# A change to a kernel

A Trainium2 kernel in raw Bass. Each change is traced through the code before it is run; then its result is given, and at the end why.

## The inputs

From the reference program:

~~~python
kernel_name = 'mk_rec_standalone_d1_rec_r8_7b5d07'
_drawn_inputs = setup_inputs
def setup_inputs(seed: int=0):
    np.random.seed(seed)
    _w = jnp.asarray
    def _rec_inputs():
        import jax
        import jax.numpy as jnp
        _rk = jax.random.key(seed)
        r_padded_embeddings = -0.000161372 + 0.999968 * jax.random.normal(jax.random.fold_in(_rk, 1), (512, 200, 128), jnp.float32)
        r_lengths = jax.random.randint(jax.random.fold_in(_rk, 2), (512,), 1, 200, jnp.int32)
        return (r_padded_embeddings, r_lengths)
    r_padded_embeddings, r_lengths = _rec_inputs()
    def _L0_rec_setup():
        import jax, jax.numpy as jnp
        import numpy as np
        LN_EPS = 1e-05
        key = jax.random.key(seed)
        k1, k2, k3 = jax.random.split(key, 3)
        B, L, D = (512, 200, 128)
        padded_embeddings = jax.random.normal(k1, (B, L, D), dtype=jnp.float32)
        lengths = jnp.maximum(jax.random.randint(k2, (B,), 0, L), 1).astype(jnp.int64)
        w_att = jax.random.normal(k3, (D,), dtype=jnp.float32) * (1.0 / np.sqrt(D))
        b_att = jnp.zeros((1,), dtype=jnp.float32)
        ln_gamma = jnp.ones((D,), dtype=jnp.float32)
        ln_beta = jnp.zeros((D,), dtype=jnp.float32)
        return {'padded_embeddings': padded_embeddings, 'lengths': lengths, 'w_att': w_att, 'b_att': b_att, 'ln_gamma': ln_gamma, 'ln_beta': ln_beta}
    _L0_rec_all = _L0_rec_setup()
    _L0_rec_in = {k: v for k, v in _L0_rec_all.items() if k in ('w_att', 'b_att', 'ln_gamma', 'ln_beta')}
    del _L0_rec_all
    return {'r_padded_embeddings': r_padded_embeddings, 'r_lengths': r_lengths, 'L0_rec_w_att': _L0_rec_in['w_att'], 'L0_rec_b_att': _L0_rec_in['b_att'], 'L0_rec_ln_gamma': _L0_rec_in['ln_gamma'], 'L0_rec_ln_beta': _L0_rec_in['ln_beta']}
def setup_inputs(seed=0):
    import zlib
    import numpy as np
    out = dict(_drawn_inputs(seed))
    spreads = {'L0_rec_ln_gamma': (1.0, 0.2), 'L0_rec_ln_beta': (0.0, 0.1)}
    factors = {}
    for name, (base, spread) in spreads.items():
        noise = np.random.default_rng([zlib.crc32(name.encode()), seed]).standard_normal(out[name].shape)
        drawn = base * np.exp(spread * noise) if base else spread * noise
        out[name] = jnp.asarray(drawn.astype(out[name].dtype))
    for name, factor in factors.items():
        out[name] = (out[name] * factor).astype(out[name].dtype)
    return out
~~~

## The kernel

This version passes the check below. Lines that stand in the diff are not repeated here, as marked.

~~~python
from contextlib import ExitStack
import concourse.bass as bass
from concourse import mybir
ALU = mybir.AluOpType
ACT = mybir.ActivationFunctionType
AX_X = mybir.AxisListType.X
F32 = mybir.dt.float32
I32 = mybir.dt.int32
P = 128
LN_EPS = 1e-5
MASKED = -3.0e38
def attention_pool_layernorm(nc, x, lengths, w_att, b_att, ln_gamma, ln_beta, out):
    B, L, D = x.shape
    SEGS = 8
    ROWS = L // SEGS
    TB = P // SEGS
    TILES = B // TB
    PB = 2 * TB
# ... lines 19 to 27 stand in the diff
    with ExitStack() as ctx:
        def sb(name, shape, dt=F32):
            return ctx.enter_context(nc.sbuf_tensor(name, shape, dt))
        def psum(name, shape):
            return ctx.enter_context(nc.psum_tensor(name, shape, F32))
        def sem(name):
            return ctx.enter_context(nc.semaphore(name))
        xs = [sb(f"x_slot{s}", [P, ROWS, D]) for s in range(SLOTS)]
        w_rep = sb("w_rep", [P, D])
        gamma_rep = sb("gamma_rep", [P, D])
        beta_rep = sb("beta_rep", [P, D])
        b_rep = sb("b_rep", [P, 1])
        ident = sb("ident", [P, P])
        sel = sb("sel", [P, 3 * TB])
        fold = sb("fold", [P, PB])
        len_i = sb("len_i", [TILES, TB], I32)
        len_f = sb("len_f", [TILES, TB])
        len_off = sb("len_off", [TILES, TB])
        len_end = sb("len_end", [TILES, TB])
        len_exp = sb("len_exp", [TILES, TB, SEGS])
        len_p = sb("len_p", [P, TILES])
# ... lines 49 to 74 stand in the diff
        len_ps = psum("len_ps", [P, 512])
# ... lines 76 to 93 stand in the diff
        seg_max_turned = sem("seg_max_turned")
        batch_max_ready = sem("batch_max_ready")
        neg_max_spread = sem("neg_max_spread")
        neg_max_turned = sem("neg_max_turned")
# ... lines 98 to 127 stand in the diff
                    load(g, s)
            for g in range(ROUNDS):
                sp.wait_ge(result_ready, g + 1)
                sp.dma_start(out_rounds[g], result[:, g, :]).then_inc(out_written, 16)
# ... lines 132 to 145 stand in the diff
            pool.iota(pos[:, :], pattern=[[1, ROWS]], base=0, channel_multiplier=ROWS,
# ... lines 147 to 402 stand in the diff
    import numpy as _np
    import concourse.bacc as _bacc
    from concourse import mybir as _mybir
    from concourse.bass_utils import run_bass_kernel_spmd as _run
    nc = _bacc.Bacc("TRN2", target_bir_lowering=False, num_devices=1)
    arrays, args = {}, []
    for name in _INS:
        a = _np.ascontiguousarray(inputs[name])
        arrays[f"in_{name}_dram"] = a
        args.append(nc.dram_tensor(f"in_{name}_dram", a.shape, _mybir.dt.from_np(a.dtype), kind="ExternalInput").ap())
    B, _, D = inputs['r_padded_embeddings'].shape
    args.append(nc.dram_tensor("out_dram", (B, D), _mybir.dt.float32, kind="ExternalOutput").ap())
    attention_pool_layernorm(nc, *args)
    r = _run(nc, [arrays], core_ids=[0])
    return r.results[0]["out_dram"]
~~~

## The check

Each version is built for the chip and then run in the instruction-level simulator with its race detector on. The run must end, and the outputs must be finite and agree with the reference within bounds. A version can fail by a data race, a semaphore race, a deadlock, NaN or inf, wrong values, a read of memory that it has not written, or a refusal by the build. The simulator fills memory that was never written with NaN and refuses most reads of bytes that still belong to an earlier tile. The race detector takes semaphore waits and drains, with what follows from them, as order. Queue order serves between TensorE's matmuls and transposes, except in the row-tile case below; on another engine it does not order a compute instruction's write after an earlier compute instruction's read, whatever the distance. It also counts as data races, when nothing orders them, two engines on one PSUM bank and 32-partition quadrant, reads included; two matmuls from different row tiles of one tiling mode into one bank and quadrant; and two Pool instructions in which different Q7 cores both read or both write the same 16 partitions, the cores being counted from each operand's start partition. A wait on an engine's compute instruction covers its earlier compute instructions. Most reads of SBUF or PSUM bytes last written under another tensor's name are refused, padding included.

## Change 1, to the kernel above

~~~diff
--- before.py
+++ after.py
@@ -19,9 +19,10 @@
     GROUPS = P // PB
     SLOTS = 2 * GROUPS
     ROUNDS = TILES // SLOTS
-    DVE_ROWS = 17
-    POOL_ROWS = ROWS - DVE_ROWS
-    assert L % SEGS == 0 and D == P and PB == 32 and TILES % SLOTS == 0
+    BUFS = 4
+    POOL_ROWS = 9
+    HALF = ROWS // 2
+    assert L % SEGS == 0 and D == P and PB == 32 and TILES % SLOTS == 0 and SLOTS % BUFS == 0
     x_tiles = x.rearrange("(t b) (s j) d -> t (b s) (j d)", b=TB, s=SEGS)
     out_rounds = out.rearrange("(g p) d -> g p d", p=P)
     len_tiles = lengths.rearrange("(t b) -> t b", b=TB)
@@ -49,26 +50,24 @@
         pos = sb("pos", [P, ROWS])
         is_pad = sb("is_pad", [P, TILES, ROWS])
         penalty = sb("penalty", [P, TILES, ROWS])
-        dve_prods = sb("dve_prods", [P, 2, DVE_ROWS, D])
-        prods = sb("prods", [P, 2, POOL_ROWS, D])
-        scores = sb("scores", [P, 2, 2, ROWS])
-        masked = sb("masked", [P, 2, 2, ROWS])
-        seg_max = sb("seg_max", [P, 2, 2])
-        batch_max = sb("batch_max", [2, 2, TB])
-        neg_max_exp = sb("neg_max_exp", [2, 2, TB, SEGS])
-        neg_max = sb("neg_max", [P, 2, 2])
-        probs = sb("probs", [P, 2, 2, ROWS])
-        seg_sum = sb("seg_sum", [P, 2, 2])
-        weights = sb("weights", [P, 2, 2, ROWS, PB])
+        dve_prods = sb("dve_prods", [P, 2, ROWS - POOL_ROWS, D])
+        pool_prods = sb("pool_prods", [P, 2, POOL_ROWS, D])
+        scores = sb("scores", [P, BUFS, ROWS])
+        masked = sb("masked", [P, BUFS, ROWS])
+        seg_max = sb("seg_max", [P, BUFS])
+        batch_max = sb("batch_max", [1, BUFS, TB])
+        neg_max_exp = sb("neg_max_exp", [1, BUFS, TB, SEGS])
+        neg_max = sb("neg_max", [P, BUFS])
+        probs = sb("probs", [P, BUFS, ROWS])
+        seg_sum = sb("seg_sum", [P, BUFS])
+        weights = sb("weights", [P, BUFS, ROWS, PB])
         partial = sb("partial", [P, 2, D])
-        inv_sum = sb("inv_sum", [P, 1])
-        pooled = sb("pooled", [P, ROUNDS, D])
+        raw = sb("raw", [P, ROUNDS, D + 1])
         stats = sb("stats", [P, ROUNDS, 6])
         mean_var = sb("mean_var", [P, ROUNDS, 2])
-        var_eps = sb("var_eps", [P, ROUNDS])
+        eps_z2 = sb("eps_z2", [P, ROUNDS])
         std = sb("std", [P, ROUNDS])
         rstd = sb("rstd", [P, ROUNDS])
-        normed = sb("normed", [P, ROUNDS, D])
         scaled = sb("scaled", [P, ROUNDS, D])
         result = sb("result", [P, ROUNDS, D])
         w_ps = psum("w_ps", [P, 512])
@@ -76,18 +75,22 @@
         seg_max_ps = psum("seg_max_ps", [P, 512])
         neg_max_ps = psum("neg_max_ps", [P, 512])
         partial_ps = [psum(f"partial_ps{k}", [P, 512]) for k in range(2)]
-        pooled_ps = psum("pooled_ps", [P, 512])
-        consts_landed = sem("consts_landed")
-        x_landed = [sem(f"x_landed{s}") for s in range(SLOTS)]
-        tiles_summed = sem("tiles_summed")
-        sel_step = sem("sel_step")
+        raw_ps = psum("raw_ps", [P, 512])
+        w_landed = sem("w_landed")
+        len_landed = sem("len_landed")
+        b_landed = sem("b_landed")
+        gamma_landed = sem("gamma_landed")
+        beta_landed = sem("beta_landed")
+        select_step = sem("select_step")
         consts_made = sem("consts_made")
-        setup_dve = sem("setup_dve")
+        weights_zeroed = sem("weights_zeroed")
+        setup_step = sem("setup_step")
         len_exp_ready = sem("len_exp_ready")
         len_p_ready = sem("len_p_ready")
         w_ps_ready = sem("w_ps_ready")
+        x_landed = [sem(f"x_landed{s}") for s in range(SLOTS)]
+        dve_scores = sem("dve_scores")
         prods_ready = sem("prods_ready")
-        dve_scores = sem("dve_scores")
         act_scores = sem("act_scores")
         masked_ready = sem("masked_ready")
         seg_max_ready = sem("seg_max_ready")
@@ -98,30 +101,40 @@
         neg_max_ready = sem("neg_max_ready")
         probs_ready = sem("probs_ready")
         weights_ready = sem("weights_ready")
+        tiles_summed = sem("tiles_summed")
         partial_copied = sem("partial_copied")
-        pooled_summed = sem("pooled_summed")
-        pooled_read = sem("pooled_read")
-        inv_ready = sem("inv_ready")
-        pooled_ready = sem("pooled_ready")
+        raw_summed = sem("raw_summed")
+        raw_copied = sem("raw_copied")
         stats_ready = sem("stats_ready")
-        mean_ready = sem("mean_ready")
-        var_ready = sem("var_ready")
+        mean_var_ready = sem("mean_var_ready")
+        eps_z2_ready = sem("eps_z2_ready")
         std_ready = sem("std_ready")
         rstd_ready = sem("rstd_ready")
-        normed_ready = sem("normed_ready")
         scaled_ready = sem("scaled_ready")
         result_ready = sem("result_ready")
         out_written = sem("out_written")
         def row_vector(v):
             return v.rearrange("(o d) -> o d", o=1)
+        def each_step(step, eng):
+            for s in range(SLOTS):
+                step(0, s, lambda back, s=s: (s - back, s - back) if s >= back else None)
+            with eng.Fori(1, ROUNDS) as g:
+                for s in range(SLOTS):
+                    step(g, s, lambda back, g=g, s=s: (SLOTS * g + s - back, (s - back) % SLOTS))
+        LAST = TILES - 1
         block = ctx.enter_context(nc.Block())
         @block.sync
         def _(sp):
             def load(g, s):
                 sp.dma_start(xs[s][:, :, :].rearrange("p j d -> p (j d)"),
                              x_tiles[g * SLOTS + s]).then_inc(x_landed[s], 16)
+            sp.dma_start(w_rep[:, :], row_vector(w_att).broadcast_to([P, D])).then_inc(w_landed, 16)
+            sp.dma_start(len_i[:, :], len_tiles).then_inc(len_landed, 16)
+            sp.dma_start(b_rep[:, :], row_vector(b_att).broadcast_to([P, 1])).then_inc(b_landed, 16)
             for s in range(SLOTS):
                 load(0, s)
+            sp.dma_start(gamma_rep[:, :], row_vector(ln_gamma).broadcast_to([P, D])).then_inc(gamma_landed, 16)
+            sp.dma_start(beta_rep[:, :], row_vector(ln_beta).broadcast_to([P, D])).then_inc(beta_landed, 16)
             with sp.Fori(1, ROUNDS) as g:
                 for s in range(SLOTS):
                     sp.wait_ge(tiles_summed, (g - 1) * SLOTS + s + 1)
@@ -132,14 +145,14 @@
             sp.wait_ge(out_written, 16 * ROUNDS)
         @block.gpsimd
         def _(pool):
-            pool.memset(ident[:, :], 1.0).then_inc(sel_step, 1)
-            pool.memset(sel[:, :], 1.0).then_inc(sel_step, 1)
-            pool.wait_ge(sel_step, 2)
+            pool.memset(ident[:, :], 1.0).then_inc(select_step, 1)
+            pool.memset(sel[:, :], 1.0).then_inc(select_step, 1)
+            pool.wait_ge(select_step, 2)
             pool.affine_select(out=ident[:, :], in_=ident[:, :], compare_op=ALU.is_equal, fill=0.0, base=0,
                                pattern=[[-1, P]], channel_multiplier=1).then_inc(consts_made, 1)
             pool.affine_select(out=sel[:, :], in_=sel[:, :], compare_op=ALU.is_ge, fill=0.0, base=SEGS * TB,
-                               pattern=[[-SEGS, 3 * TB]], channel_multiplier=1).then_inc(sel_step, 1)
-            pool.wait_ge(sel_step, 3)
+                               pattern=[[-SEGS, 3 * TB]], channel_multiplier=1).then_inc(select_step, 1)
+            pool.wait_ge(select_step, 3)
             pool.affine_select(out=sel[:, :], in_=sel[:, :], compare_op=ALU.is_ge, fill=0.0,
                                base=SEGS - 1 - SEGS * TB,
                                pattern=[[SEGS, 3 * TB]], channel_multiplier=-1).then_inc(consts_made, 1)
@@ -147,256 +160,240 @@
                       allow_small_or_imprecise_dtypes=True).then_inc(consts_made, 1)
             pool.iota(len_off[:, :], pattern=[[L, TB]], base=0, channel_multiplier=0,
                       allow_small_or_imprecise_dtypes=True).then_inc(consts_made, 1)
-            pool.memset(weights[:, :, :, :, :].rearrange("p a b j c -> p (a b j c)"), 0.0).then_inc(consts_made, 1)
-            def multiply(g, i, k, first):
-                s = 2 * i + k
+            pool.memset(weights[:, :, :, :].rearrange("p b j c -> p (b j c)"), 0.0).then_inc(weights_zeroed, 1)
+            pool.wait_ge(consts_made, 4)
+            pool.wait_ge(weights_zeroed, 1)
+            pool.wait_ge(w_landed, 16)
+            def multiply(g, s, two_back):
                 pool.wait_ge(x_landed[s], 16 * (g + 1))
-                if s == 0 and first:
-                    pool.wait_ge(consts_landed, 80)
-                if s >= 2 or not first:
-                    pool.wait_ge(act_scores, SLOTS * g + s - 1)
-                pool.tensor_tensor(prods[:, k, :, :], xs[s][:, DVE_ROWS:ROWS, :],
+                if two_back:
+                    pool.wait_ge(act_scores, two_back[0] + 1)
+                pool.tensor_tensor(pool_prods[:, s % 2, :, :], xs[s][:, 0:POOL_ROWS, :],
                                    w_rep[:, :].unsqueeze(1).to_broadcast([P, POOL_ROWS, D]),
                                    ALU.mult).then_inc(prods_ready, 1)
-            def spread(n, par, first):
-                if first:
-                    pool.wait_ge(consts_made, 5)
-                pool.wait_ge(probs_ready, n + 1)
-                for k in range(2):
-                    pool.tensor_tensor(
-                        weights[:, par, k, :, k * TB:(k + 1) * TB],
-                        probs[:, par, k, :].unsqueeze(2).to_broadcast([P, ROWS, TB]),
-                        sel[:, TB:2 * TB].unsqueeze(1).to_broadcast([P, ROWS, TB]),
-                        ALU.mult).then_inc(weights_ready, 1)
-            def round_(g, first):
-                for i in range(GROUPS):
-                    multiply(g, i, 0, first)
-                    multiply(g, i, 1, first)
-                    if i > 0 or not first:
-                        n = GROUPS * g + i - 1
-                        if i >= 3 or not first:
-                            pool.wait_ge(tiles_summed, 2 * (n - 1))
-                        spread(n, (i - 1) % 2, first)
-            round_(0, True)
-            with pool.Fori(1, ROUNDS) as g:
-                round_(g, False)
-            pool.wait_ge(tiles_summed, 2 * (GROUPS * ROUNDS - 2))
-            spread(GROUPS * ROUNDS - 1, 1, False)
+            def spread(t, s, reused):
+                b, half = s % BUFS, s % 2
+                pool.wait_ge(probs_ready, t + 1)
+                if reused:
+                    pool.wait_ge(tiles_summed, t - BUFS + 1)
+                pool.tensor_tensor(
+                    weights[:, b, :, half * TB:(half + 1) * TB],
+                    probs[:, b, :].unsqueeze(2).to_broadcast([P, ROWS, TB]),
+                    sel[:, TB:2 * TB].unsqueeze(1).to_broadcast([P, ROWS, TB]),
+                    ALU.mult).then_inc(weights_ready, 1)
+            def step(g, s, back):
+                multiply(g, s, back(2))
+                if back(2):
+                    spread(*back(2), reused=back(2 + BUFS) is not None)
+            each_step(step, pool)
+            for t in (LAST - 1, LAST):
+                spread(t, t % SLOTS, True)
         @block.scalar
         def _(act):
-            act.dma_start(w_rep[:, :], row_vector(w_att).broadcast_to([P, D])).then_inc(consts_landed, 16)
-            act.dma_start(len_i[:, :], len_tiles).then_inc(consts_landed, 16)
-            act.dma_start(b_rep[:, :], row_vector(b_att).broadcast_to([P, 1])).then_inc(consts_landed, 16)
-            act.dma_start(gamma_rep[:, :], row_vector(ln_gamma).broadcast_to([P, D])).then_inc(consts_landed, 16)
-            act.dma_start(beta_rep[:, :], row_vector(ln_beta).broadcast_to([P, D])).then_inc(consts_landed, 16)
-            act.wait_ge(consts_landed, 80)
+            act.wait_ge(w_landed, 16)
             act.copy(w_ps[:, 0:D], w_rep[:, :]).then_inc(w_ps_ready, 1)
-            def sum_rows(g, i, k, first, lo, hi):
-                s = 2 * i + k
-                if lo == 0:
-                    act.wait_ge(prods_ready, SLOTS * g + s + 1)
-                    if k == 0 and (i >= 2 or not first):
-                        act.wait_ge(masked_ready, GROUPS * g + i - 1)
-                for r in range(lo, hi):
-                    done = act.activation(prods[:, k, r, :], prods[:, k, r, :], ACT.Copy,
-                                          accum_out=scores[:, i % 2, k, DVE_ROWS + r:DVE_ROWS + r + 1])
-                    if r == POOL_ROWS - 1:
+            def sum_rows(s, lo, hi):
+                for j in range(lo, hi):
+                    done = act.activation(pool_prods[:, s % 2, j, :], pool_prods[:, s % 2, j, :], ACT.Copy,
+                                          accum_out=scores[:, s % BUFS, j:j + 1])
+                    if j == POOL_ROWS - 1:
                         done.then_inc(act_scores, 1)
-            def spread_max(n, par):
-                act.wait_ge(batch_max_ready, n + 1)
-                act.activation(neg_max_exp[:, par, :, :],
-                               batch_max[:, par, :].unsqueeze(2).to_broadcast([2, TB, SEGS]),
+            def spread_max(t, s):
+                b = s % BUFS
+                act.wait_ge(batch_max_ready, t + 1)
+                act.activation(neg_max_exp[:, b, :, :], batch_max[:, b, :].unsqueeze(2).to_broadcast([1, TB, SEGS]),
                                ACT.Copy, scale=-1.0).then_inc(neg_max_spread, 1)
-            def exponentials(n, par):
-                act.wait_ge(neg_max_turned, n + 1)
-                act.copy(neg_max[:, par, :], neg_max_ps[:, 0:2]).then_inc(neg_max_ready, 1)
-                act.wait_ge(neg_max_ready, n + 1)
-                for k in range(2):
-                    done = act.activation(probs[:, par, k, :], masked[:, par, k, :], ACT.Exp,
-                                          bias=neg_max[:, par, k:k + 1], accum_out=seg_sum[:, par, k:k + 1])
-                done.then_inc(probs_ready, 1)
-            def copy_partial(n, par):
-                act.wait_ge(tiles_summed, 2 * n + 2)
+            def exponentials(t, s):
+                b = s % BUFS
+                act.wait_ge(neg_max_turned, t + 1)
+                act.copy(neg_max[:, b:b + 1], neg_max_ps[:, 0:1]).then_inc(neg_max_ready, 1)
+                act.wait_ge(neg_max_ready, t + 1)
+                act.activation(probs[:, b, :], masked[:, b, :], ACT.Exp, bias=neg_max[:, b:b + 1],
+                               accum_out=seg_sum[:, b:b + 1]).then_inc(probs_ready, 1)
+            def copy_partial(t, s):
+                par = (s // 2) % 2
+                act.wait_ge(tiles_summed, t + 2)
                 act.copy(partial[:, par, :], partial_ps[par][:, 0:D]).then_inc(partial_copied, 1)
-            half = POOL_ROWS // 2
-            def round_(g, first):
-                for i in range(GROUPS):
-                    n = GROUPS * g + i
-                    before = i > 0 or not first
-                    if i >= 2 or not first:
-                        copy_partial(n - 2, i % 2)
-                    sum_rows(g, i, 0, first, 0, POOL_ROWS)
-                    sum_rows(g, i, 1, first, 0, half)
-                    if before:
-                        spread_max(n - 1, (i - 1) % 2)
-                    sum_rows(g, i, 1, first, half, POOL_ROWS)
-                    if before:
-                        exponentials(n - 1, (i - 1) % 2)
-            round_(0, True)
-            with act.Fori(1, ROUNDS) as g:
-                round_(g, False)
-            last = GROUPS * ROUNDS - 1
-            copy_partial(last - 1, 0)
-            spread_max(last, 1)
-            exponentials(last, 1)
-            for g in range(ROUNDS):
-                if g == ROUNDS - 1:
-                    copy_partial(last, 1)
-                act.wait_ge(var_ready, g + 1)
-                act.activation(std[:, g:g + 1], var_eps[:, g:g + 1], ACT.Sqrt).then_inc(std_ready, 1)
+            def step(g, s, back):
+                act.wait_ge(prods_ready, SLOTS * g + s + 1)
+                if back(BUFS):
+                    act.wait_ge(masked_ready, back(BUFS)[0] + 1)
+                sum_rows(s, 0, 2)
+                if back(1):
+                    spread_max(*back(1))
+                sum_rows(s, 2, 5)
+                if back(1):
+                    exponentials(*back(1))
+                sum_rows(s, 5, POOL_ROWS)
+                if s % 2 == 0 and back(4):
+                    copy_partial(*back(4))
+            each_step(step, act)
+            spread_max(LAST, LAST % SLOTS)
+            exponentials(LAST, LAST % SLOTS)
+            copy_partial(LAST - 3, (LAST - 3) % SLOTS)
+            def deviation(g, z):
+                act.activation(eps_z2[:, g:g + 1], z, ACT.Square, scale=LN_EPS ** 0.5).then_inc(eps_z2_ready, 1)
+                act.wait_ge(eps_z2_ready, g + 1)
+                act.wait_ge(mean_var_ready, g + 1)
+                act.activation(std[:, g:g + 1], mean_var[:, g, 1:2], ACT.Sqrt,
+                               bias=eps_z2[:, g:g + 1]).then_inc(std_ready, 1)
+            act.wait_ge(raw_copied, ROUNDS - 1)
+            for g in range(ROUNDS - 1):
+                deviation(g, raw[:, g, D:D + 1])
+            copy_partial(LAST - 1, (LAST - 1) % SLOTS)
+            act.wait_ge(raw_summed, TILES // 2)
+            deviation(ROUNDS - 1, raw_ps[:, D:D + 1])
         @block.tensor
         def _(pe):
-            pe.wait_ge(consts_made, 5)
+            pe.wait_ge(consts_made, 4)
             pe.wait_ge(len_exp_ready, 1)
             pe.matmul(len_ps[:, 0:TILES], len_exp[:, :, :].rearrange("t b s -> t (b s)"),
                       ident[0:TILES, 0:TILES], start=True, stop=True).then_inc(len_p_ready, 1)
-            def pair(g, i, first):
-                n = GROUPS * g + i
-                par = i % 2
-                pe.wait_ge(seg_max_ready, n + 1)
-                pe.matmul(seg_max_ps[0:2, 0:P], seg_max[:, par, :], ident[:, :],
+            def turn_max(t, s):
+                pe.wait_ge(seg_max_ready, t + 1)
+                pe.matmul(seg_max_ps[0:1, 0:P], seg_max[:, s % BUFS:s % BUFS + 1], ident[:, :],
                           start=True, stop=True).then_inc(seg_max_turned, 1)
-                pe.wait_ge(neg_max_spread, n + 1)
-                pe.matmul(neg_max_ps[:, 0:2], neg_max_exp[:, par, :, :].rearrange("t b s -> t (b s)"),
-                          ident[0:2, 0:2], start=True, stop=True).then_inc(neg_max_turned, 1)
-                for m in range(2 * ROWS):
-                    k, j = divmod(m, ROWS)
+            def turn_back(t, s):
+                pe.wait_ge(neg_max_spread, t + 1)
+                pe.matmul(neg_max_ps[:, 0:1], neg_max_exp[:, s % BUFS, :, :].rearrange("o b s -> o (b s)"),
+                          ident[0:1, 0:1], start=True, stop=True).then_inc(neg_max_turned, 1)
+            def weighted_sums(t, s, lo, hi):
+                if lo == 0:
+                    pe.wait_ge(weights_ready, t + 1)
+                for j in range(lo, hi):
+                    m = (s % 2) * ROWS + j
                     q = m % GROUPS
-                    if j == 0:
-                        pe.wait_ge(weights_ready, SLOTS * g + 2 * i + k + 1)
-                    done = pe.matmul(partial_ps[par][PB * q:PB * (q + 1), 0:D], weights[:, par, k, j, :],
-                                     xs[2 * i + k][:, j, :], start=(m < GROUPS), stop=(m >= 2 * ROWS - GROUPS))
+                    done = pe.matmul(partial_ps[(s // 2) % 2][PB * q:PB * (q + 1), 0:D], weights[:, s % BUFS, j, :],
+                                     xs[s][:, j, :], start=(m < GROUPS), stop=(m >= 2 * ROWS - GROUPS))
                     if j == ROWS - 1:
                         done.then_inc(tiles_summed, 1)
-                if i == 0 and not first:
-                    pe.wait_ge(pooled_read, g)
-                pe.wait_ge(partial_copied, n + 1)
+            def fold_groups(pair, s):
+                i, par, b = s // 2, (s // 2) % 2, s % BUFS
                 rows = slice(PB * i, PB * (i + 1))
-                pe.matmul(pooled_ps[rows, 0:D], fold[:, :], partial[:, par, :], start=True, stop=True)
-                pe.matmul(pooled_ps[rows, D:D + 1], sel[:, TB:3 * TB], seg_sum[:, par, 0:1],
-                          start=True, stop=False)
-                pe.matmul(pooled_ps[rows, D:D + 1], sel[:, 0:2 * TB], seg_sum[:, par, 1:2],
-                          start=False, stop=True).then_inc(pooled_summed, 1)
-            for i in range(GROUPS):
-                pair(0, i, True)
-            with pe.Fori(1, ROUNDS) as g:
-                for i in range(GROUPS):
-                    pair(g, i, False)
+                pe.wait_ge(partial_copied, pair + 1)
+                pe.matmul(raw_ps[rows, 0:D], fold[:, :], partial[:, par, :], start=True, stop=True)
+                pe.matmul(raw_ps[rows, D:D + 1], sel[:, TB:3 * TB], seg_sum[:, b:b + 1], start=True, stop=False)
+                pe.matmul(raw_ps[rows, D:D + 1], sel[:, 0:2 * TB], seg_sum[:, b + 1:b + 2],
+                          start=False, stop=True).then_inc(raw_summed, 1)
+            def step(g, s, back):
+                if back(3):
+                    weighted_sums(*back(3), HALF, ROWS)
+                if back(1):
+                    turn_max(*back(1))
+                    turn_back(*back(1))
+                if back(2):
+                    weighted_sums(*back(2), 0, HALF)
+                if s % 2 == 0 and back(4):
+                    if s == 4 and back(SLOTS):
+                        pe.wait_ge(raw_copied, g)
+                    fold_groups(GROUPS * g + s // 2 - 2, back(4)[1])
+            each_step(step, pe)
+            weighted_sums(LAST - 2, (LAST - 2) % SLOTS, HALF, ROWS)
+            weighted_sums(LAST - 1, (LAST - 1) % SLOTS, 0, HALF)
+            turn_max(LAST, LAST % SLOTS)
+            weighted_sums(LAST - 1, (LAST - 1) % SLOTS, HALF, ROWS)
+            turn_back(LAST, LAST % SLOTS)
+            fold_groups(TILES // 2 - 2, (LAST - 3) % SLOTS)
+            weighted_sums(LAST, LAST % SLOTS, 0, ROWS)
+            fold_groups(TILES // 2 - 1, (LAST - 1) % SLOTS)
         @block.vector
         def _(dve):
-            dve.wait_ge(consts_landed, 80)
-            dve.wait_ge(consts_made, 5)
-            dve.tensor_copy(len_f[:, :], len_i[:, :]).then_inc(setup_dve, 1)
+            dve.wait_ge(len_landed, 16)
+            dve.wait_ge(consts_made, 4)
+            dve.tensor_copy(len_f[:, :], len_i[:, :]).then_inc(setup_step, 1)
             dve.tensor_reduce(fold[:, :], ident[:, :].rearrange("p (q c) -> p c q", q=GROUPS), AX_X,
-                              ALU.add).then_inc(setup_dve, 1)
-            dve.wait_ge(setup_dve, 2)
-            dve.tensor_tensor(len_end[:, :], len_f[:, :], len_off[:, :], ALU.add).then_inc(setup_dve, 1)
-            dve.wait_ge(setup_dve, 3)
+                              ALU.add).then_inc(setup_step, 1)
+            dve.wait_ge(setup_step, 2)
+            dve.tensor_tensor(len_end[:, :], len_f[:, :], len_off[:, :], ALU.add).then_inc(setup_step, 1)
+            dve.wait_ge(setup_step, 3)
             dve.tensor_copy(len_exp[:, :, :],
                             len_end[:, :].unsqueeze(2).to_broadcast([TILES, TB, SEGS])).then_inc(len_exp_ready, 1)
             dve.wait_ge(len_p_ready, 1)
-            dve.tensor_copy(len_p[:, :], len_ps[:, 0:TILES]).then_inc(setup_dve, 1)
-            dve.wait_ge(setup_dve, 4)
+            dve.tensor_copy(len_p[:, :], len_ps[:, 0:TILES]).then_inc(setup_step, 1)
+            dve.wait_ge(setup_step, 4)
             dve.tensor_tensor(is_pad[:, :, :], pos[:, :].unsqueeze(1).to_broadcast([P, TILES, ROWS]),
                               len_p[:, :].unsqueeze(2).to_broadcast([P, TILES, ROWS]),
-                              ALU.is_ge).then_inc(setup_dve, 1)
-            dve.wait_ge(setup_dve, 5)
+                              ALU.is_ge).then_inc(setup_step, 1)
+            dve.wait_ge(setup_step, 5)
+            dve.wait_ge(b_landed, 16)
             dve.tensor_scalar(penalty[:, :, :], is_pad[:, :, :], MASKED, b_rep[:, 0:1],
-                              ALU.mult, ALU.add).then_inc(setup_dve, 1)
-            dve.wait_ge(setup_dve, 6)
+                              ALU.mult, ALU.add).then_inc(setup_step, 1)
+            dve.wait_ge(setup_step, 6)
             dve.wait_ge(w_ps_ready, 1)
-            def score_rows(g, i, k, lo, hi, first):
-                if lo == 0:
-                    dve.wait_ge(x_landed[2 * i + k], 16 * (g + 1))
-                    if i > 0 or not first:
-                        dve.wait_ge(dve_scores, SLOTS * g + 2 * i + k - 1)
+            def score_rows(s, lo, hi):
                 for j in range(lo, hi):
-                    done = dve.tensor_tensor_reduce(dve_prods[:, k, j, :], xs[2 * i + k][:, j, :], w_ps[:, 0:D],
-                                                    1.0, 0.0, ALU.mult, ALU.add,
-                                                    scores[:, i % 2, k, j:j + 1])
-                    if j == DVE_ROWS - 1:
+                    done = dve.tensor_tensor_reduce(dve_prods[:, s % 2, j - POOL_ROWS, :], xs[s][:, j, :],
+                                                    w_ps[:, 0:D], 1.0, 0.0, ALU.mult, ALU.add,
+                                                    scores[:, s % BUFS, j:j + 1])
+                    if j == ROWS - 1:
                         done.then_inc(dve_scores, 1)
-            def mask(g, i, n, par):
-                dve.wait_ge(dve_scores, 2 * n + 2)
-                dve.wait_ge(act_scores, 2 * n + 2)
-                t = SLOTS * g + 2 * i
-                dve.tensor_tensor(masked[:, par, :, :], scores[:, par, :, :], penalty[:, bass.ds(t, 2), :],
+            def mask(t, s):
+                b = s % BUFS
+                dve.wait_ge(dve_scores, t + 1)
+                dve.wait_ge(act_scores, t + 1)
+                dve.tensor_tensor(masked[:, b:b + 1, :], scores[:, b:b + 1, :], penalty[:, bass.ds(t, 1), :],
                                   ALU.add).then_inc(masked_ready, 1)
-            def segment_max(n, par):
-                dve.wait_ge(masked_ready, n + 1)
-                dve.tensor_reduce(seg_max[:, par, :], masked[:, par, :, :], AX_X, ALU.max).then_inc(seg_max_ready, 1)
-            def across_segments(n, par):
-                dve.wait_ge(seg_max_turned, n + 1)
-                dve.tensor_reduce(batch_max[:, par, :],
-                                  seg_max_ps[0:2, 0:P].rearrange("t (b s) -> t b s", s=SEGS),
+            def segment_max(t, s):
+                b = s % BUFS
+                dve.wait_ge(masked_ready, t + 1)
+                dve.tensor_reduce(seg_max[:, b:b + 1], masked[:, b, :], AX_X, ALU.max).then_inc(seg_max_ready, 1)
+            def across_segments(t, s):
+                dve.wait_ge(seg_max_turned, t + 1)
+                dve.tensor_reduce(batch_max[:, s % BUFS, :],
+                                  seg_max_ps[0:1, 0:P].rearrange("o (b s) -> o b s", s=SEGS),
                                   AX_X, ALU.max).then_inc(batch_max_ready, 1)
-            def invert_sums(g):
-                dve.wait_ge(pooled_summed, GROUPS * (g + 1))
-                dve.reciprocal(inv_sum[:, :], pooled_ps[:, D:D + 1]).then_inc(inv_ready, 1)
-            def divide(g):
-                dve.wait_ge(inv_ready, g + 1)
-                dve.tensor_scalar(pooled[:, bass.ds(g, 1), :].rearrange("p o d -> p (o d)"),
-                                  pooled_ps[:, 0:D], inv_sum[:, 0:1], None,
-                                  ALU.mult).then_inc(pooled_read, 1)
+            def step(g, s, back):
+                dve.wait_ge(x_landed[s], 16 * (g + 1))
+                if back(2):
+                    dve.wait_ge(dve_scores, back(2)[0] + 1)
+                lo = POOL_ROWS
+                score_rows(s, lo, lo + 6)
+                if back(1):
+                    mask(*back(1))
+                score_rows(s, lo + 6, lo + 8)
+                if back(1):
+                    segment_max(*back(1))
+                score_rows(s, lo + 8, lo + 12)
+                if back(1):
+                    across_segments(*back(1))
+                score_rows(s, lo + 12, ROWS)
+                if s == 3 and back(SLOTS):
+                    dve.wait_ge(raw_summed, GROUPS * g)
+                    dve.bn_stats(stats[:, bass.ds(g - 1, 1), :].rearrange("p o d -> p (o d)"),
+                                 raw_ps[:, 0:D]).then_inc(stats_ready, 1)
+                    dve.tensor_copy(raw[:, bass.ds(g - 1, 1), :].rearrange("p o d -> p (o d)"),
+                                    raw_ps[:, 0:D + 1]).then_inc(raw_copied, 1)
+            each_step(step, dve)
+            mask(LAST, LAST % SLOTS)
+            segment_max(LAST, LAST % SLOTS)
+            across_segments(LAST, LAST % SLOTS)
             def moments(g):
-                dve.wait_ge(pooled_read, g + 1)
-                dve.bn_stats(stats[:, bass.ds(g, 1), :].rearrange("p o d -> p (o d)"),
-                             pooled[:, bass.ds(g, 1), :].rearrange("p o d -> p (o d)")).then_inc(stats_ready, 1)
-            def round_(g, first):
-                for i in range(GROUPS):
-                    before = i > 0 or not first
-                    n = GROUPS * g + i - 1
-                    par = (i - 1) % 2
-                    score_rows(g, i, 0, 0, 8, first)
-                    if before:
-                        if i > 0:
-                            mask(g, i - 1, n, par)
-                        else:
-                            mask(g - 1, GROUPS - 1, n, par)
-                    score_rows(g, i, 0, 8, 10, first)
-                    if before:
-                        segment_max(n, par)
-                    score_rows(g, i, 0, 10, DVE_ROWS, first)
-                    if before:
-                        across_segments(n, par)
-                    score_rows(g, i, 1, 0, DVE_ROWS, first)
-                    if i == 1 and not first:
-                        invert_sums(g - 1)
-                    if i == 1 and not first:
-                        divide(g - 1)
-                        moments(g - 1)
-            round_(0, True)
-            with dve.Fori(1, ROUNDS) as g:
-                round_(g, False)
-            last = GROUPS * ROUNDS - 1
-            mask(ROUNDS - 1, GROUPS - 1, last, 1)
-            segment_max(last, 1)
-            across_segments(last, 1)
-            def variance(g):
                 dve.wait_ge(stats_ready, g + 1)
-                dve.bn_aggr(mean_var[:, g, :], stats[:, g, :]).then_inc(mean_ready, 1)
-                dve.wait_ge(mean_ready, g + 1)
-                dve.tensor_scalar(var_eps[:, g:g + 1], mean_var[:, g, 1:2], LN_EPS, None,
-                                  ALU.add).then_inc(var_ready, 1)
+                dve.bn_aggr(mean_var[:, g, :], stats[:, g, :]).then_inc(mean_var_ready, 1)
+            def centre(g, r):
+                dve.wait_ge(mean_var_ready, g + 1)
+                dve.scalar_tensor_tensor(scaled[:, g, :], r, mean_var[:, g, 0:1], gamma_rep[:, :],
+                                         ALU.subtract, ALU.mult).then_inc(scaled_ready, 1)
             def normalise(g):
                 dve.wait_ge(std_ready, g + 1)
                 dve.reciprocal(rstd[:, g:g + 1], std[:, g:g + 1]).then_inc(rstd_ready, 1)
                 dve.wait_ge(rstd_ready, g + 1)
-                dve.tensor_scalar(normed[:, g, :], pooled[:, g, :], mean_var[:, g, 0:1], rstd[:, g:g + 1],
-                                  ALU.subtract, ALU.mult).then_inc(normed_ready, 1)
-                dve.wait_ge(normed_ready, g + 1)
-                dve.tensor_tensor(scaled[:, g, :], normed[:, g, :], gamma_rep[:, :], ALU.mult).then_inc(scaled_ready, 1)
                 dve.wait_ge(scaled_ready, g + 1)
-                dve.tensor_tensor(result[:, g, :], scaled[:, g, :], beta_rep[:, :], ALU.add).then_inc(result_ready, 1)
+                dve.scalar_tensor_tensor(result[:, g, :], scaled[:, g, :], rstd[:, g:g + 1], beta_rep[:, :],
+                                         ALU.mult, ALU.add).then_inc(result_ready, 1)
+            dve.wait_ge(gamma_landed, 16)
+            dve.wait_ge(beta_landed, 16)
+            dve.wait_ge(raw_copied, ROUNDS - 1)
             for g in range(ROUNDS - 1):
-                variance(g)
+                moments(g)
+                centre(g, raw[:, g, 0:D])
             for g in range(ROUNDS - 1):
                 normalise(g)
             g = ROUNDS - 1
-            invert_sums(g)
-            divide(g)
+            dve.wait_ge(raw_summed, TILES // 2)
+            dve.bn_stats(stats[:, g, :], raw_ps[:, 0:D]).then_inc(stats_ready, 1)
             moments(g)
-            variance(g)
+            centre(g, raw_ps[:, 0:D])
             normalise(g)
 _INS = ['r_padded_embeddings', 'r_lengths', 'L0_rec_w_att', 'L0_rec_b_att', 'L0_rec_ln_gamma', 'L0_rec_ln_beta']
 def kernel(**inputs):
~~~

### Trace

1. The hunks, in order.
- Constants: `BUFS = 4`, `POOL_ROWS = 9`, `HALF = 12`. With L=200: ROWS=25, TB=16, TILES=32, PB=32, GROUPS=4, SLOTS=8, ROUNDS=4, LAST=31.
- SBUF: per-tile buffers indexed `s % BUFS`; new `raw` [128,4,129], `eps_z2`, `pool_prods`.
- PSUM and semaphores: `pooled_ps` becomes `raw_ps`; one semaphore per constant DMA; `weights_zeroed`, `raw_summed`, `raw_copied`, `eps_z2_ready`.
- `each_step`: `back(k)` gives (t−k, slot), or None in round 0 when s<k.
- SP: the constant DMAs move here from ScalarE.
- Pool: `multiply(t)`, then `spread(t−2)`.
- ScalarE: per tile `sum_rows`, `spread_max(t−1)`, `exponentials(t−1)`, `copy_partial(t−4)`; new `deviation` tail reading `raw` and `raw_ps`.
- TensorE: split `weighted_sums`, `turn_max`, `turn_back`, `fold_groups`.
- VectorE: score rows 9..24, `bn_stats` and a copy from `raw_ps`, a new tail.

2. Counts. `consts_made` has four increments: ident select, second sel select, the `pos` iota (its tail line is printed) and `len_off`; the waits ask 4. `select_step` goes 2, then 3. Each constant semaphore has one DMA and a wait for 16. All agree.

3. Can the pipeline cycle? Step t, for example t=5: DVE `mask(4)` needs `act_scores>=5` from ACT step 4's last rows. ACT step 5 `spread_max(4)` needs `batch_max_ready>=5` from DVE step 5, which needs PE step 5 `turn_max(4)`. Ahead of it PE runs `weighted_sums(2, HALF, ROWS)` with no wait. `weighted_sums(3,0,HALF)` needs Pool `spread(3)` in Pool step 5, which needs `probs_ready>=4` from ACT step 4. Pool `multiply(6)` follows `spread(3)`, and ACT step 6 needs it. `spread(t−2)` with reuse needs `tiles_summed>=t−5`, reached at PE step t−3. `copy_partial(t−4)` needs `tiles_summed>=t−2`, tile t−3 finished at the start of PE step t. SP reloads slot s for tile t after tile t−8, finished at PE step t−5. At s=3, g=1 (t=11) DVE waits `raw_summed>=4`: pair 3 folds at PE step 10, after ACT step 10's copy. Every edge points backward or within the step without a loop.

4. `xs[s]` reload. PE's reads are covered by `tiles_summed`. Pool and DVE reads of tile t precede it through prods_ready → act_scores → masked → probs_ready → weights_ready → tiles_summed. Ordered.

5. `pool_prods[:, s % 2]` is rewritten after `act_scores >= t−1`, the last ACT row of tile t−2, which covers the earlier ones. `dve_prods` likewise waits on `dve_scores >= t−1`. `scores[:, b]`: ACT waits `masked_ready >= t−3`. DVE overwrites at step t what its own `mask(t−4)` read; `segment_max(t−4)` waited `masked_ready>=t−3` earlier on DVE, which closes it.

6. `masked[:, b]` for tile t is written in DVE step t+1 and was read by Exp(t−4) in ACT step t−3. `mask(t)` waits `act_scores>=t+1`, a later ACT instruction, so it is covered. `probs[:, b]` for tile t is written in ACT step t+1, last read by `spread(t−4)` in Pool step t−2; ACT step t+1 waited on `multiply(t+1)`, later on Pool. Covered.

7. Does Exp overwrite `seg_sum` before the fold reads it? Pair (0,1), b=0,1, folds at the end of PE step 4. Exp(4) writes `seg_sum[:, 0]` in ACT step 5 after `neg_max_turned>=5`, which is `turn_back(4)` in PE step 5, later than that fold. Exp(3) in step 4 writes b=3, while pair (2,3) folds at step 6 and is overwritten by Exp(6) after PE step 7. The fold's read follows the writes through `partial_copied`, a later ACT copy. Both directions hold.

8. Single-bank `seg_max_ps`, `neg_max_ps`. `turn_max(t)` waits on `segment_max(t)`, later on DVE than `across_segments(t−1)`. `turn_back(t)` waits on `spread_max(t)`, later on ACT than the copy of t−1. `neg_max_exp[b]`, `batch_max[b]`, `seg_max[b]` and `neg_max[b]` are rewritten four tiles on, behind the same chain.

9. `partial_ps[par]`. Tile 4 (par 0, start=True for m=0..3) begins in PE step 6. ACT copied pair 0 in ACT step 4, and PE waited `partial_copied>=1` in step 4's fold. While ACT copies bank 0 at step 4, PE writes tiles 2 and 3 into bank 1. Accumulation order m=0..11, 12..24, 25..36, 37..49 is kept: tile 2 first half at step 4, second half at step 5 before tile 3's first half. `partial[:, par]` rewrite at ACT step t+4 waits `tiles_summed` from PE step t+4, after the fold of step t.

10. `raw_ps` in the loop. Fold rows: s=4 gives i=0, s=6 i=1, next round s=0 i=2, s=2 i=3. DVE reads after `raw_summed>=4g`; the next fold, at s=4, waits `raw_copied>=g`, the copy that follows `bn_stats`. In the fold, the second start=True clears the bits of the bank and quadrant but leaves columns 0..127 as data, and only column 128 accumulates. Pair indices: g=1, s=0 gives 4+0−2=2, matching slot 4, i=2.

11. Values. With raw = z·pooled, (raw−mean)/sqrt(var+eps·z²) equals the normalised pooled vector; `Square` with scale √eps gives eps·z². `centre` multiplies by gamma, `normalise` by rstd and adds beta. The halves of `weights[:, b]` follow s%2, fixed for a given b since BUFS is even, so the other half stays zero from the memset that Pool waits on.

12. Tail, rounds 0..2. ACT and DVE read `raw` in SBUF after `raw_copied>=3`; `raw[:, g]` was written at t=11, 19, 27. `copy_partial(28)` and `copy_partial(30)` give `partial_copied` 15 and 16, as folds 14 and 15 require. The ACT tail's waits on `mean_var_ready` are met before DVE needs `raw_summed>=16`, so no cycle.

13. Tail, last round. Who touches `raw_ps` after the sixteenth fold? ACT: `act.wait_ge(raw_summed, TILES // 2)`, then `deviation(ROUNDS - 1, raw_ps[:, D:D + 1])`, whose first instruction is the `Square` activation reading column 128 on all 128 partitions. DVE: `dve.wait_ge(raw_summed, TILES // 2)`, then `dve.bn_stats(stats[:, g, :], raw_ps[:, 0:D])`, columns 0..127 on all partitions. `raw_ps` is [128,512] fp32, 2 KiB per partition, one bank. Is either read ordered after the other? The `mean_var_ready` wait in `deviation` comes after the Square, not before it. Before `bn_stats`, DVE's last wait on ACT is `std_ready>=3` in `normalise(2)`, which covers ACT only through `deviation(2)`. The same semaphore value releases both reads, and nothing lies between them. `centre(3, raw_ps[:, 0:D])` is likewise unordered with the Square, as `std_ready>=4` is waited only afterwards. The Trainium skill, "PSUM — Partial Sum Buffer", states that a ScalarE read and a VectorE read of one bank and quadrant collide even on disjoint columns, and the check counts two engines on one bank and quadrant, when nothing orders them, reads included, as a data race.

14. New operands. `scalar_tensor_tensor` takes one PSUM tensor input with SBUF others starting at partition 0; Pool touches only SBUF; ACT's bias is an SBUF [128,1] operand waited on through `eps_z2_ready`. PSUM holds seven tensors for eight banks. `bn_stats` from PSUM is a VectorE read, which is allowed.

15. Weighing. The loop's reuses close in steps 4 to 10, and no printed line invites a refusal. The unordered ACT and DVE reads of `raw_ps` in step 13 stand on every schedule. The run should reach the tail and fail there with a PSUM bank conflict reported as a data race.

Verdict before the run: it fails with a data race (chance of passing: 6 in 100).

### Result

The version failed with a data race.

~~~text
PsumBankConflict: PSUM bank conflict (core 0): Activation READ(raw_ps) and the earlier DVE READ(raw_ps) both use PSUM bank 6, partitions 0-31, and nothing orders them: the earlier instruction is DVE instruction #1146 and engine Activation is only synchronized with DVE instructions through #1138.
Prior Instruction I-1737 : DVE BNStats wait:S[raw_summed]>=16 out=[dt.float32@stats_set+18:[[24, 128], [1, 6]]] in=[dt.float32@raw_ps_set:[[512, 128], [1, 128]]]  update:S[stats_ready]++1
Current Instruction I-638 : ACT Activation wait:S[raw_summed]>=16 out=[dt.float32@eps_z2_set+3:[[4, 128], [1, 1]]] in=[dt.float32@raw_ps_set+128:[[512, 128], [1, 1]], 0, 0.0031622776601683794, 0] func=ActivationFunctionType.Square  update:S[eps_z2_ready]++1
~~~

## Trying a fix

Step 13 found it: Activation's `Square` of `raw_ps` and DVE's BNStats, both released by `raw_summed>=16`, share bank 6. A repair that leaves both engines reading this bank must order `Square` against both DVE reads. A DVE wait on `eps_z2_ready` before `bn_stats` covers `centre` too.

~~~diff
--- before.py
+++ after.py
@@ -392,4 +392,5 @@
             g = ROUNDS - 1
             dve.wait_ge(raw_summed, TILES // 2)
+            dve.wait_ge(eps_z2_ready, ROUNDS)
             dve.bn_stats(stats[:, g, :], raw_ps[:, 0:D]).then_inc(stats_ready, 1)
             moments(g)
~~~

The fourth `eps_z2_ready` increment is the last `Square`, so `bn_stats` and `centre` both follow it. Before that `Square`, Activation needs only `mean_var_ready` up to 3, `tiles_summed` and `raw_summed`, none of which depends on the held DVE code, so no cycle forms. The last `Sqrt` still gets `mean_var_ready` 4 afterwards. No buffer or count changes. What remains is a fault the conflict hid, such as a value error in the new normalisation. Chance of passing: 90 in 100.

The patched version passed the check.

The run confirms that this one wait orders `Square` before `bn_stats` and `centre`; the patched version was not run on a chip. It cures the fault and gives up only their overlap. The forecast's "needs only" is false: `act.wait_ge(raw_copied, ROUNDS - 1)` also stands before that `Square`, met by copies in the loop. `Square` could instead wait on `stats_ready`, with `centre` waiting on `eps_z2_ready`.

## Why change 1 failed

The check counts two engines on one PSUM bank and quadrant, when nothing orders them, as a data race, reads included. Before the change `pooled_ps` was read by VectorE alone, in `invert_sums` and `divide`, so no second reader needed an order.

A chip could be harmed where the two reads overlap in time: the Trainium skill, "PSUM — Partial Sum Buffer", reports that overlapping ScalarE and VectorE reads of one bank and quadrant raise `PSUM_COLLISION` and mostly return wrong data, disjoint columns included (not run on a chip here).

The trace in hindsight. Step 13 decided it. Step 9 is false in one detail that does not change its conclusion: while Activation copies `partial_ps[0]` at step 4, PE can write only the first half of tile 2 into the other bank, since tile 3 begins in PE step 5, after the fold that waits for `partial_copied>=1`. Its second pair, `centre(g, raw_ps[:, 0:D])` against the `Square`, is not in the message; in the patched version the wait before `bn_stats` orders that pair too. Step 2's count of four for `consts_made` used the `pos` iota, whose first line stands outside the diff. Step 14's legality of the new operands is settled for the build, which accepted them. Step 11's eps·z² algebra is kept by the patched version, which met the reference in the simulator.

To carry over. When a change lets ScalarE and VectorE read a matmul result straight from PSUM, list every engine that touches each bank and quadrant, and check that one read waits on the other. A shared wait on the producer's semaphore orders neither, and disjoint columns of one bank do not help.
